# A change to a kernel

A Trainium2 kernel in raw Bass. Each change is traced through the code before it is run; then its result is given, and at the end why.

## The inputs

From the reference program:

~~~python
kernel_name = 'mk_gnn_ffn_d1_gnn_r32_8a2679'
~~~

The reference program's inputs, by name, type and shape:

~~~text
x: float32 [3125, 256]
src: int32 [53125]
dst: int32 [53125]
L0_gnn_W: float32 [256, 256]
L0_ffn_router_w: float32 [8, 256]
L0_ffn_w1: float32 [8, 256, 256]
L0_ffn_b1: float32 [8, 256]
L0_ffn_w2: float32 [8, 256, 256]
L0_ffn_b2: float32 [8, 256]
~~~

## The kernel

This version passes the check below. Parts that the changes do not touch are left out, as marked.

~~~python
import concourse.bass as bass
from concourse import mybir
from contextlib import ExitStack
F32 = mybir.dt.float32
F16 = mybir.dt.float16
I32 = mybir.dt.int32
U32 = mybir.dt.uint32
ALU = mybir.AluOpType
ACT = mybir.ActivationFunctionType
AXX = mybir.AxisListType.X
P = 128
def gnn_moe(nc, x, src, dst, W, router_w, w1, b1, w2, b2, out):
    N, D = x.shape
    E = src.shape[0]
    NE = router_w.shape[0]
    KD = D // P
    NT = -(-N // P)
# ... lines 18 to 27 left out
    SPT = GPT // SETW
# ... lines 29 to 32 left out
    NS = NT * SPT
    BT = 5
    NB = NT // BT
# ... lines 36 to 46 left out
    MAXR = -(-EP // WIN)
    EPS = 1e-5
    CONSTS = 14
    assert NT % BT == 0 and NB % 2 == 1 and EP >= E and KD == 2 and NT * P == NP
    ctx = ExitStack()
    with ctx:
        def sb(name, shape, dt):
            return ctx.enter_context(nc.sbuf_tensor(name, shape, dt))
        def sem(name):
            return ctx.enter_context(nc.semaphore(name))
        X = sb("X", [P, NT, D], F32)
        identf = sb("identf", [P, P], F32)
        identh = sb("identh", [P, P], F16)
        WT = sb("WT", [P, KD, D], F32)
# ... lines 61 to 65 left out
        emax = sb("emax", [P, 2, 2 * NE], F32)
        etop = sb("etop", [2 * NE, 4], F32)
        eexp = sb("eexp", [2 * NE, 2], I32)
        epow = sb("epow", [2 * NE, 4], I32)
        ediag = sb("ediag", [2 * NE, 4, 2 * NE], F32)
# ... lines 71 to 76 left out
        stats = sb("stats", [P, NT, 6], F32)
        mean = sb("mean", [P, NT], F32)
        rstd = sb("rstd", [P, NT], F32)
        lt1 = sb("lt1", [P, NT], F32)
        lt2 = sb("lt2", [P, NT], F32)
        xn = sb("xn", [P, 5, D], F32)
        xT = sb("xT", [P, 5, KD, P], F32)
        turned = (xT, xn[:].rearrange("p q (k n) -> p q k n", k=KD))
        Wsb = xT[:, 0:KD, :, :].rearrange("p h k n -> p h (k n)")
        rw = xT[0:NE, KD, :, :].rearrange("p k n -> p (k n)")
        b1s = xT[0:NE, KD + 1, :, :].rearrange("p k n -> p (k n)")
# ... lines 88 to 102 left out
        GT = 8
        REG = NP + P
# ... lines 105 to 108 left out
        MUL = BT * NE
# ... lines 110 to 113 left out
        wparts = half(NE * 2 * 2 * KD * D).rearrange("p (e o s w) -> p e o s w", e=NE, o=2, s=2)
        xn2 = half(2 * BT * D * 2).bitcast(F32).rearrange("p (t d) -> p t d", d=D)
# ... lines 116 to 125 left out
        def lay(base, first, end):
            at = [first]
            def piece(rows, shape, dt):
# ... lines 129 to 132 left out
                v = base[0:rows, at[0] // 2:(at[0] + size) // 2]
                at[0] += size
                assert at[0] <= end
# ... lines 136 to 164 left out
        wf = second[:, 0:2 * NE * 2 * KD * D].bitcast(F32).rearrange("p (e o w) -> p e o w", e=NE, o=2)
        wpass = arena[:, 0:2 * NE * 2 * KD * D].bitcast(F32).rearrange("p (e o w) -> p e o w", e=NE, o=2)
        assert NE * 2 * KD * D * 4 <= SECOND
# ... lines 168 to 179 left out
        moe = lay(arena, MOE, 2 * ARENA)
# ... lines 181 to 199 left out
        hot2 = moe(P, [BT, NE], F32)
        picked = moe(P, [BT, NE], F32)
        ranks = moe(P, [BT, NE], F32)
        hots16 = moe(P, [BT, NE], F16)
        carry = moe(P, [NE], F32)
        carry16 = moe(P, [2, NE], F16)
        m12 = moe(P, [4, BT], F32)
# ... lines 207 to 213 stand in the diff
        tsel2 = moe(P, [MT, NE], F32)
        tab = moe(P, [8, MT], F32)
        zrow = moe(P, [ROW // 2], I32)
        badI = moe(P, [MT], I32)
        infos = moe(P, [MT, 2], F32)
        otherI = moe(P, [MT], I32)
        samef = moe(P, [MT], F32)
        idxI = moe(P, [MT], I32)
        b1t = moe(P, [KD, MT], F32)
        spread = moe(P, [4, 2 * NE], F32)
# ... lines 224 to 237 left out
        roundsI = sb("roundsI", [1, 1], I32)
        gbase = sb("gbase", [P, NG], F32)
        keytab = sb("keytab", [P, NT, GROUP], F16)
        iotaf = sb("iotaf", [P, P], F32)
        iotah = sb("iotah", [P, P], F16)
        ones = sb("ones", [2 * NE, P], F32)
        zerosh = sb("zerosh", [P, P], F16)
# ... lines 245 to 250 stand in the diff
        ybuf = nc.dram_tensor("expert_rows", [2 * NP, D], F32, kind="Internal").ap()
        edge_table = nc.dram_tensor("edge_table", [TAB, 1], F32, kind="Internal").ap()
        s_pad = sem("pads_written")
        s_edges = sem("edges_loaded")
        s_x = sem("x_loaded")
        s_w = sem("small_weights_loaded")
        s_b2 = sem("output_biases_loaded")
        s_const = sem("constants_ready")
        s_v = sem("vector_chain")
# ... lines 260 to 278 left out
        s_var = sem("variance_ready")
        s_sum = sem("row_sums_ready")
        s_std = sem("std_ready")
# ... lines 282 to 299 left out
        s_cc = sem("counts_copied")
# ... lines 301 to 303 left out
        s_aa = sem("aggregates_added")
        s_window = sem("window_starts_seen")
        s_round_end = sem("round_done")
        s_vr = sem("vector_chain_in_rounds")
        s_stat = sem("tile_statistics_done")
        s_disp = [sem(f"chunks_dispatched_{u}") for u in range(RB)]
        s_xt = [sem(f"tile_rows_loaded_{u}") for u in range(XR)]
# ... lines 311 to 316 stand in the diff
        s_lg = sem("logits_in_psum")
        s_ex = sem("shifted_logits_ready")
        s_exd = sem("exponentials_ready")
        s_hs = sem("picked_experts_ready")
        s_rk = sem("ranks_in_psum")
        s_pos = sem("row_positions_ready")
        s_xup = sem("residual_rows_added")
        s_xhi = sem("first_row_parts_ready")
        s_xlo = sem("second_row_parts_ready")
# ... lines 326 to 328 left out
        s_erow = sem("largest_expert_weights_in_psum")
        s_epow = sem("powers_of_two_ready")
        s_espread = sem("powers_of_two_in_psum")
# ... lines 332 to 346 left out
        s_planes = [sem(f"expert_rows_loaded_{c}") for c in range(NB)]
# ... lines 348 to 352 left out
        CB = 4
# ... lines 354 to 356 left out
        AGR = NB * NT
# ... lines 358 to 360 left out
        SHIFT = BT + 1
        AFTER_SET = {1: 0, 3: 1, 5: 2, 7: 3}
        XUP = float(1 << 11)
        LAG = 2
        TABS = 13
# ... lines 366 to 369 left out
        EXPO = float(127 + 15 + 126 - (D.bit_length() - 1))
        def expert_values(engine, tensor, g, top):
            return nc.values_load_multi_w_load_instructions(
                tensor[0:1, g * GT:(g + 1) * GT], engines=(engine,), min_val=0, max_val=top,
                skip_runtime_bounds_check_because="the list of tiles is clamped where it is made")[1]
        def half_slot(q):
# ... lines 376 to 385 stand in the diff
            AHEAD = 2
            for q in range(AHEAD):
                rows(0, q)
            with eng.Fori(0, NT // 5 - 1) as i:
                for q in range(5):
                    n = q + AHEAD
# ... lines 392 to 397 left out
        def chunk_at(t):
            return ((t - SHIFT) // BT, (t - SHIFT) % BT) if t >= SHIFT else None
# ... lines 400 to 404 left out
        def _(sp):
# ... lines 406 to 417 left out
            for a in range(0, FULL, 6):
                sp.dma_start(X[:, a:a + 6, :],
                             x[a * P:(a + 6) * P, :].rearrange("(t p) c -> p t c", p=P)).then_inc(s_x, 16)
            cut = TAIL // 16 * 16
            sp.dma_start(X[0:cut, FULL, :], x[FULL * P:FULL * P + cut, :]).then_inc(s_x, 16)
            sp.dma_start(X[cut:TAIL, FULL, :], x[FULL * P + cut:N, :]).then_inc(s_x, 16)
# ... lines 424 to 428 left out
            for o, dram in enumerate((w1, w2)):
                for e in range(NE):
                    sp.dma_start(wpass[:, e, o, :].rearrange("p (k c) -> p k c", k=KD),
                                 dram[e, :, :].rearrange("(k p) c -> p k c", p=P)).then_inc(s_wpass, 16)
            sp.wait_ge(s_rounds, 1)
            R = sp.value_load(roundsI[0:1, 0:1], min_val=1, max_val=MAXR)
            with sp.Fori(0, R) as r:
                for t in range(NT):
                    sp.wait_ge(s_cc, r * NS + (t + 1) * SPT + CB)
# ... lines 438 to 441 left out
            sp.wait_ge(s_cnt, R * NS + CF)
            def load_expert(e):
                for o, dram in enumerate((w1, w2)):
                    sp.dma_start(wf[:, bass.ds(e, 1), o, :].rearrange("p a (k c) -> p (a k) c", k=KD),
# ... lines 446 to 449 left out
            sp.wait_ge(s_tabs, TABS)
# ... lines 451 to 457 left out
            ends = nc.values_load_multi_w_load_instructions(
                tailI[0:1, :], engines=(mybir.EngineType.SP,), min_val=0, max_val=NE * REG,
                skip_runtime_bounds_check_because="an expert has at most as many rows as there are nodes")[1]
# ... lines 461 to 463 left out
            for u in range(RB):
                sp.wait_ge(s_disp[u], 16 * 2 * BT * len(range(u, NB, RB)))
# ... lines 466 to 471 left out
            for g in range(NGR):
                at = expert_values(mybir.EngineType.SP, rowI, g, NE * REG)
                for u in range(GT // 2):
                    load_rows(g * GT + u, at[u])
                for u in range(0, GT, 2):
                    load_notes(sp, g * GT + u, at[u])
                for u in range(GT // 2, GT):
                    load_rows(g * GT + u, at[u])
# ... lines 480 to 483 left out
            for c in range(NB):
                sp.dma_start(yplanes[:, c * BT:(c + 1) * BT, :, :], planes[:, c * BT:(c + 1) * BT, :, :]).then_inc(s_planes[c], 16)
            for c in range(NB):
                sp.wait_ge(s_fin, (c + 1) * BT)
                n = BT if c < NB - 1 else BT - 1
                t = c * BT
                sp.dma_start(out[t * P:(t + n) * P, :].rearrange("(t p) c -> p t c", p=P),
                             X[:, t:t + n, :]).then_inc(s_out, 16)
            sp.dma_start(out[FULL * P:FULL * P + cut, :], X[0:cut, FULL, :]).then_inc(s_out, 16)
            sp.dma_start(out[FULL * P + cut:N, :], X[cut:TAIL, FULL, :]).then_inc(s_out, 16)
            sp.wait_ge(s_out, 16 * (NB + 2))
        @block.gpsimd
        def _(pool):
# ... lines 497 to 500 left out
            pool.memset(X[:, FULL, :], 0.0).then_inc(s_pad, 1)
            pool.sem_inc(s_hadd, HR)
            n = [0]
            def const(ins):
                n[0] += 1
                ins.then_inc(s_const, 1)
# ... lines 507 to 510 left out
            const(pool.memset(identf[:], 0.0))
            pool.wait_ge(s_const, n[0])
            const(pool.affine_select(out=identf[:], in_=identf[:], compare_op=ALU.not_equal, fill=1.0,
                                     base=0, pattern=[[-1, P]], channel_multiplier=1))
            const(pool.memset(ones[:], 1.0))
# ... lines 516 to 523 left out
            const(pool.tensor_copy(identh[:], identf[:]))
# ... lines 525 to 544 left out
            with pool.Fori(0, NT // 5) as i:
                for q in range(5):
                    t = i * 5 + q
                    pool.wait_ge(s_hself, t + 1 + HR)
                    xt = X[:, bass.ds(t, 1), :].rearrange("p o d -> p (o d)")
                    pool.tensor_tensor(xt, xt, hself[:, q, :], ALU.add).then_inc(s_hadd, 1)
            R = pool.value_load(roundsI[0:1, 0:1], min_val=1, max_val=MAXR)
            with pool.Fori(0, R) as r:
# ... lines 553 to 556 left out
            pool.wait_ge(s_wg, R * (16 * NH) + 16 * NH)
            pool.wait_ge(s_aa, R * AGR + AF)
# ... lines 559 to 561 left out
            def table(ins):
                k[0] += 1
                ins.then_inc(s_tabs, 1)
# ... lines 565 to 577 left out
            pool.wait_ge(s_tabs, k[0])
# ... lines 579 to 582 left out
            assert k[0] == TABS
            for c in range(NB):
                pool.wait_ge(s_xhi, (c + 1) * BT)
                pool.wait_ge(s_xlo, (c + 1) * BT)
# ... lines 587 to 593 left out
            for j in range(MT):
# ... lines 595 to 600 left out
                if j == 0:
                    pool.wait_ge(s_xlo, NT)
                if j < NT:
                    pool.tensor_scalar(X[:, j, :], X[:, j, :], xgain[:, j:j + 1], xshift[:, j:j + 1],
                                       ALU.mult, ALU.add).then_inc(s_xup, 1)
        @block.scalar
        def _(act):
            act.sem_inc(s_cc, CB)
# ... lines 609 to 613 left out
            act.activation(WT[:], bank[5][:, :].rearrange("p (k n) -> p k n", k=KD), ACT.Copy).then_inc(s_wTc, 1)
            act.activation(rwT[:], bank[6][:, 0:KD * NE].rearrange("p (k n) -> p k n", k=KD), ACT.Copy).then_inc(s_wTc, 1)
            act.activation(b1T[:], bank[6][:, 64:64 + KD * NE].rearrange("p (k n) -> p k n", k=KD),
                           ACT.Copy).then_inc(s_wTc, 1)
            act.wait_ge(s_x, 16 * (FULL // 6 + 2))
            for t in range(NT):
                act.wait_ge(s_sum, t + 1)
                act.activation(xn[:, t % 5, :], X[:, t, :], ACT.Copy, accum_out=lt1[:, t:t + 1]).then_inc(s_sum, 1)
            act.wait_ge(s_sum, NT + 5)
            act.activation(lt3[:], lt1[:], ACT.Copy, scale=-1.0 / D).then_inc(s_sum, 1)
            act.wait_ge(s_sum, NT + 6)
            for t in range(NT):
                act.wait_ge(s_sum, NT + t + 2)
                act.activation(xn[:, t % 5, :], X[:, t, :], ACT.Square, bias=lt3[:, t:t + 1],
                               accum_out=lt2[:, t:t + 1]).then_inc(s_sum, 1)
            act.wait_ge(s_wpass, 16 * 2 * NE)
            for o in range(2):
                for x in range(NE):
                    act.activation(wpass[:, x, o, :], wpass[:, x, o, :], ACT.Abs,
                                   accum_out=emax[:, 0, o * NE + x:o * NE + x + 1]).then_inc(s_emax, 1)
            act.wait_ge(s_sum, 2 * NT + 6)
            act.activation(lt1[:], lt2[:], ACT.Copy, scale=1.0 / D, bias=EPS).then_inc(s_var, 1)
            act.wait_ge(s_var, 1)
            act.activation(lt2[:], lt1[:], ACT.Sqrt).then_inc(s_std, 1)
            act.wait_ge(s_deg, 1)
            halves = bank[7][0:DL, 0:DH].rearrange("p (t h) -> p t h", h=2)
            for h in range(2):
                act.activation(deg[h * DL:(h + 1) * DL, :], halves[:, :, h], ACT.Sqrt, bias=1.0).then_inc(s_sqrt, 1)
            def copy_rows(i, q):
                act.wait_ge(s_tr, i * 5 + (q + 1 + HR))
                act.activation(xT[:, q, :, :], row_slot(q).rearrange("p (k n) -> p k n", k=KD),
                               ACT.Copy).then_inc(s_xT, 1)
            def copy_features(i, q):
                t = i * 5 + q
                act.wait_ge(s_rs, 1)
                act.wait_ge(s_h, t + 1)
                act.activation(H[:, 0, bass.ds(t, 1), :].rearrange("p o d -> p (o d)"), feat_slot(q),
                               ACT.Copy, scale=rsup[:, bass.ds(t, 1)])
                act.wait_ge(s_rs, 1)
# ... lines 653 to 658 stand in the diff
                    act.wait_ge(s_cnt, r * NS + (t * SPT + g + 1 + CF))
                    act.activation(CNT[:, t % 2, :].rearrange("p (a d) -> p a d", a=NT)[:, :, g * SD:(g + 1) * SD],
                                   bank[g % CB][:, 0:NT * SD].rearrange("p (a d) -> p a d", a=NT),
                                   ACT.Copy).then_inc(s_cc, 1)
            act.wait_ge(s_rounds, 1)
            R = act.value_load(roundsI[0:1, 0:1], min_val=1, max_val=MAXR)
# ... lines 665 to 680 stand in the diff
                for q in range(BT):
                    t = c * BT + q
                    act.activation(rows16[:, c % RB, q, 0:D], xn2[:, t % (2 * BT), :], ACT.Copy,
                                   scale=XUP).then_inc(s_xhi, 1)
            def exponentials(c):
                act.wait_ge(s_ex, c + 1)
                act.activation(probs[:], logits[:], ACT.Exp).then_inc(s_exd, 1)
            def first_parts(c):
                for n in HI[c]:
                    x, o = n // 2, n % 2
                    act.wait_ge(s_es, 1)
# ... lines 692 to 706 stand in the diff
            for u in range(RB):
                act.wait_ge(s_disp[u], 16 * 2 * BT * len(range(u, NB, RB)))
            rows_at = expert_values(mybir.EngineType.Activation, rowI, 0, NE * REG)
            for u in range(1, GT, 2):
                load_notes(act, u, rows_at[u])
            act.wait_ge(s_scal, 1)
            for j in range(MT):
# ... lines 714 to 716 left out
                for f in range(KD):
                    act.activation(hidf[:, j % 2, f * P:(f + 1) * P], bank[j % HB][:, f * P:(f + 1) * P], ACT.Gelu,
                                   bias=b1t[:, f, j:j + 1], scale=tab[:, 0, j:j + 1]).then_inc(s_gelu, 1)
# ... lines 720 to 722 left out
                act.activation(hid[:, j % HB, 0, :], hidf[:, j % 2, :], ACT.Copy,
                               scale=tab[:, 1, j:j + 1]).then_inc(s_hhi, 1)
# ... lines 725 to 731 left out
        def _(dve):
# ... lines 733 to 735 left out
            def link(ins):
                count[0] += 1
                ins.then_inc(s_v, 1)
                dve.wait_ge(s_v, count[0])
# ... lines 740 to 744 left out
            dve.tensor_reduce(chmax[:], eval_[:].rearrange("p (q e) -> p q e", q=EQ), AXX, ALU.max).then_inc(s_val, 1)
            L = EQ * P - 1
            link(dve.tensor_tensor(wide[0:EC, 0:L], fdst[:, 0:L], fdst[:, 1:L + 1], ALU.is_gt))
            link(dve.tensor_reduce(unsorted[:], wide[0:EC, 0:L], AXX, ALU.add))
# ... lines 749 to 755 left out
            for h in range(NH):
                link(dve.tensor_scalar(cmpb[:], bank[1][:, 0:NCH], thr[:, h:h + 1], None, ALU.is_lt))
                last = dve.tensor_reduce(cg[:, h:h + 1], cmpb[:], AXX, ALU.add)
# ... lines 759 to 761 left out
            dve.tensor_reduce(wmax[:, 0:1], Wsb.rearrange("p h c -> p (h c)"), AXX, ALU.max).then_inc(s_wmax, 1)
            dve.tensor_reduce(wmax[:, 1:2], Wsb.rearrange("p h c -> p (h c)"), AXX, ALU.min).then_inc(s_wmax, 1)
            dve.tensor_reduce(bmax[0:NE, 0:1], b1s, AXX, ALU.max)
            link(dve.tensor_reduce(bmax[0:NE, 1:2], b1s, AXX, ALU.min))
# ... lines 766 to 786 left out
            dve.tensor_reduce(wtop[:, 0:1], bank[3][0:1, 0:P], AXX, ALU.max)
            link(dve.tensor_reduce(wtop[:, 1:2], bank[3][0:1, P:2 * P], AXX, ALU.min))
# ... lines 789 to 804 left out
            link(dve.tensor_reduce(ng[:], grow[:], AXX, ALU.add))
# ... lines 806 to 815 left out
            link(dve.tensor_tensor(diff[:, 0:NG - 1], bound[:, 1:NG], bound[:, 0:NG - 1], ALU.subtract))
            o = NH * P
            dve.tensor_reduce(small[:, 0:1], diff[:, 0:NG - 1], AXX, ALU.max)
            link(dve.tensor_tensor(rowm[:, 0:EC - 1], bound[:, o:o + EC - 1], bound[:, o + EC + 1:o + 2 * EC], ALU.is_gt))
            dve.tensor_reduce(small[:, 1:2], rowm[:, 0:EC - 1], AXX, ALU.add)
            link(dve.tensor_reduce(small[:, 2:3], bound[:, o + 2 * EC:o + 3 * EC], AXX, ALU.add))
            link(dve.tensor_tensor(small[:, 3:4], small[:, 1:2], small[:, 2:3], ALU.add))
            link(dve.tensor_scalar(small[:, 4:5], small[:, 3:4], 0.0, float(EP), ALU.is_gt, ALU.mult))
            link(dve.tensor_tensor(small[:, 5:6], small[:, 4:5], small[:, 0:1], ALU.max))
            link(dve.tensor_scalar(kcmp[:], kwin[:], small[:, 5:6], None, ALU.is_lt))
            link(dve.tensor_reduce(small[:, 6:7], kcmp[:], AXX, ALU.add))
            link(dve.tensor_scalar(small[:, 7:8], small[:, 6:7], 1.0, None, ALU.max))
            dve.tensor_copy(roundsI[:], small[:, 7:8]).then_inc(s_rounds, 1)
            source_onehots(DCUT[2], NCH // DB)
# ... lines 830 to 846 stand in the diff
                xt = X[:, bass.ds(t, 1), :].rearrange("p o d -> p (o d)")
                dve.tensor_scalar(xn[:, q, :], xt, mean[:, bass.ds(t, 1)], rstd[:, bass.ds(t, 1)],
                                  ALU.subtract, ALU.mult).then_inc(s_xn, 1)
            def split_features(i, q):
                t = i * 5 + q
                dve.wait_ge(s_hself, t + 1 + HR)
                part = H[:, :, bass.ds(t, 1), :].rearrange("p s o d -> p s (o d)")
                dve.scalar_tensor_tensor(part[:, 1, :], feat_slot(q), rsup[:, bass.ds(t, 1)], part[:, 0, :],
                                         ALU.mult, ALU.subtract).then_inc(s_hc, 1)
            dve.wait_ge(s_var, 1)
            dve.tensor_scalar(mean[:], lt3[:], -1.0, None, ALU.mult)
            layernorm_root(0)
# ... lines 859 to 861 left out
            link(dve.reciprocal(rs[:], deg[:]))
# ... lines 863 to 872 left out
            R = dve.value_load(roundsI[0:1, 0:1], min_val=1, max_val=MAXR)
            KR = 6
            with dve.Fori(0, R) as r:
                def rlink(ins, n):
                    ins.then_inc(s_vr, 1)
# ... lines 878 to 887 left out
                rlink(dve.tensor_tensor(keyf[:], keywI[:], gbase[:], ALU.subtract), 4)
# ... lines 889 to 893 left out
                def onehots(t, s):
                    n = r * NS + t * SPT + (s + 1) * SPS
# ... lines 896 to 904 left out
                def accumulate(ab, c, q):
# ... lines 906 to 908 left out
                    dve.scalar_tensor_tensor(X[:, a, :], half_slot(n), rsdown[:, a:a + 1], X[:, a, :],
# ... lines 910 to 925 left out
                        accumulate(*chunk, 4)
                for t in range(NT, NT + SHIFT):
                    ab, c = chunk_at(t)
                    for q in range(BT):
                        accumulate(ab, c, q)
                    if ab == NB - 1:
# ... lines 932 to 952 stand in the diff
                for q in range(BT):
                    t = c * BT + q
                    dve.wait_ge(s_xhi, t + 1)
                    dve.scalar_tensor_tensor(rows16[:, c % RB, q, D:2 * D], xn2[:, t % (2 * BT), :], XUP,
                                             rows16[:, c % RB, q, 0:D], ALU.mult, ALU.subtract).then_inc(s_xlo, 1)
            def pick(c):
# ... lines 959 to 962 left out
                link(dve.tensor_reduce(m12[:, 0, :], probs[:], AXX, ALU.add))
                link(dve.reciprocal(m12[:, 1, :], m12[:, 0, :]))
                link(dve.tensor_tensor(probs[:], probs[:], wide8(m12[:, 1, :]), ALU.mult))
                link(dve.tensor_reduce(m12[:, 0, :], probs[:], AXX, ALU.max))
                link(dve.tensor_tensor(eq[:], probs[:], wide8(m12[:, 0, :]), ALU.is_equal))
                link(dve.tensor_tensor(eq[:], eq[:], rev8[:], ALU.mult))
                link(dve.tensor_reduce(m12[:, 2, :], eq[:], AXX, ALU.max))
# ... lines 970 to 972 left out
                link(dve.tensor_reduce(m12[:, 1, :], picked[:], AXX, ALU.max))
                link(dve.tensor_tensor(eq[:], picked[:], wide8(m12[:, 1, :]), ALU.is_equal))
                link(dve.tensor_tensor(eq[:], eq[:], rev8[:], ALU.mult))
                link(dve.tensor_reduce(m12[:, 2, :], eq[:], AXX, ALU.max))
                link(dve.tensor_tensor(hot2[:], rev8[:], wide8(m12[:, 2, :]), ALU.is_equal))
                link(dve.tensor_tensor(picked[:], hot1[:], hot2[:], ALU.add))
                if c == NB - 1:
# ... lines 980 to 983 left out
                link(dve.reciprocal(m12[:, 3, :], m12[:, 2, :]))
# ... lines 985 to 987 left out
                link(dve.tensor_reduce(counts[:, 0, :], picked[:].rearrange("p q e -> p e q"), AXX, ALU.add))
                link(dve.tensor_tensor(carry[:], carry[:], counts[:, 0, :], ALU.add))
                dve.tensor_copy(carry16[:, (c + 1) % 2, :], carry[:]).then_inc(s_hs, 1)
            def place(c):
                dve.wait_ge(s_rk, c + 1)
                rk = bank[6][:, c * MUL:(c + 1) * MUL].rearrange("p (q e) -> p q e", e=NE)
                link(dve.tensor_tensor(ranks[:], rk, eoff[:], ALU.add))
                if c == NB - 1:
# ... lines 996 to 998 left out
                with nc.allow_low_precision(reason="sums of one exact integer and zeros"):
                    dve.tensor_reduce(posI[:, c * BT:(c + 1) * BT, 0], eq[:], AXX, ALU.add)
                    dve.tensor_reduce(posI[:, c * BT:(c + 1) * BT, 1], ranks[:], AXX, ALU.add).then_inc(s_pos, 1)
            def second_parts(pieces):
                for n in pieces:
                    x, o = n // 2, n % 2
                    dve.wait_ge(s_ew, 16 * 2 * NE)
                    dve.wait_ge(s_whi, n + 1)
                    dve.scalar_tensor_tensor(wparts[:, x, o, 1, :], wf[:, x, o, :],
                                             spread[:, 0, x + o * NE:x + o * NE + 1], wparts[:, x, o, 0, :],
# ... lines 1009 to 1015 stand in the diff
                link(dve.tensor_scalar(etop[:, 2:4], etop[:, 2:4], -1.0, EXPO1, ALU.mult, ALU.add))
                link(dve.tensor_scalar(etop[:, 0:2], etop[:, 2:4], 253.0, float(1 << 23), ALU.min, ALU.mult))
                link(dve.tensor_scalar(etop[:, 2:4], etop[:, 0:2], -1.0, 254.0 * (1 << 23), ALU.mult, ALU.add))
                link(dve.tensor_copy(epow[:], etop[:]))
                for c in range(4):
                    last = dve.tensor_scalar(ediag[:, c, :], identf[0:2 * NE, 0:2 * NE], epow[:, c:c + 1].bitcast(F32),
                                             None, ALU.mult)
# ... lines 1023 to 1048 stand in the diff
            link(dve.tensor_tensor(tiles[0:1, :], n[0:1, :], eoff[0:1, 0, :], ALU.add))
            dve.tensor_copy(tailI[:], tiles[0:1, :]).then_inc(s_tail, 1)
            dve.wait_ge(s_tail, 1)
            link(dve.tensor_scalar(tiles, n, float(P - 1), None, ALU.add))
            link(dve.tensor_copy(countsI[:], tiles))
            link(dve.tensor_scalar(countsI[:], countsI[:], 7, None, ALU.arith_shift_right))
            link(dve.tensor_copy(tiles, countsI[:]))
# ... lines 1056 to 1060 left out
            link(dve.tensor_reduce(ej, tsel[:], AXX, ALU.add))
            link(dve.tensor_tensor(tsel[:], tsel[:], per_tile(tiles), ALU.mult))
            link(dve.tensor_reduce(first, tsel[:], AXX, ALU.add))
            link(dve.tensor_tensor(first, jtab[:], first, ALU.subtract))
# ... lines 1065 to 1071 left out
            def select(out, val):
                link(dve.tensor_tensor(tsel2[:], tsel[:], per_tile(val), ALU.mult))
                link(dve.tensor_reduce(out, tsel2[:], AXX, ALU.add))
            link(dve.tensor_tensor(tsel[:], elist[:], per_expert(ej), ALU.is_equal))
            select(first, n)
            link(dve.tensor_tensor(cnt, first, cnt, ALU.subtract))
# ... lines 1078 to 1081 left out
            select(hu, spread[:, 1, 0:NE])
# ... lines 1083 to 1087 left out
            def read_notes(g):
                at = slice(g * GT, (g + 1) * GT)
                dve.wait_ge(s_inf[g], 16 * GT)
                link(dve.tensor_tensor(samef[:, at], infos[:, at, 1], ej[:, at], ALU.is_equal))
                link(dve.tensor_scalar(otherI[:, at], samef[:, at], -1.0, 1.0, ALU.mult, ALU.add))
                link(dve.tensor_tensor(idxI[:, at], infos[:, at, 0].bitcast(I32), otherI[:, at], ALU.add))
                dve.tensor_tensor(idxI[:, at], idxI[:, at], badI[:, at], ALU.bitwise_or).then_inc(s_idx2, 1)
            def second_hidden(j):
                dve.wait_ge(s_hhi, j + 1)
                dve.scalar_tensor_tensor(hid[:, j % HB, 1, :], hidf[:, j % 2, :], tab[:, 1, j:j + 1],
                                         hid[:, j % HB, 0, :], ALU.mult, ALU.subtract).then_inc(s_hlo, 1)
# ... lines 1099 to 1116 left out
            for c in range(NB):
                dve.wait_ge(s_planes[c], 16)
                for q in range(BT):
                    t = c * BT + q
                    dve.wait_ge(s_xup, t + 1)
                    link(dve.scalar_tensor_tensor(X[:, t, :], yplanes[:, t, 0, :], cw[:, t, 0:1], X[:, t, :],
                                                  ALU.mult, ALU.add))
                    dve.scalar_tensor_tensor(X[:, t, :], yplanes[:, t, 1, :], cw[:, t, 1:2], X[:, t, :],
                                             ALU.mult, ALU.add).then_inc(s_fin, 1)
        @block.tensor
        def _(pe):
            mm = pe.matmul
# ... lines 1129 to 1133 left out
            for q in range(EQ):
                last = mm(bank[0][0:1, q * EC:(q + 1) * EC], chmax[:, q:q + 1], identf[0:EC, 0:EC], start=True, stop=True)
            last.then_inc(s_row, 1)
            for q in range(EQ):
                last = pe.transpose(bank[2][:, q * EC:(q + 1) * EC], fsrc[:, q * P:(q + 1) * P], identf[0:EC, 0:EC])
            last.then_inc(s_srcT, 1)
            pe.wait_ge(s_mrow, 1)
            mm(bank[1][:, 0:NCH], ones[0:1, :], rowp[:], start=True, stop=True).then_inc(s_mb, 1)
            pe.wait_ge(s_w, 48)
            for k in range(KD):
                for h in range(KD):
                    pe.transpose(bank[5][:, k * D + h * P:k * D + (h + 1) * P], Wsb[:, h, k * P:(k + 1) * P], identf[:])
            for k in range(KD):
                pe.transpose(bank[6][:, k * NE:(k + 1) * NE], rw[:, k * P:(k + 1) * P], identf[0:NE, 0:NE])
                last = pe.transpose(bank[6][:, 64 + k * NE:64 + (k + 1) * NE], b1s[:, k * P:(k + 1) * P], identf[0:NE, 0:NE])
            last.then_inc(s_wT, 1)
            pe.wait_ge(s_wmax, 2)
            for m in range(2):
                last = mm(bank[3][0:1, m * P:(m + 1) * P], wmax[:, m:m + 1], identf[:], start=True, stop=True)
            last.then_inc(s_wrow, 1)
            mm(bank[7][0:DL, 0:DH], zerosh[:, 0:DL], zerosh[:, 0:DH], start=True, stop=False)
            def degrees(first, end):
                for b in range(first, end):
                    pe.wait_ge(s_hots, b + 1)
                    for c in range(DB):
                        last = mm(bank[7][0:DL, 0:DH], srclows[:, b % DR, c, :], srchighs[:, b % DR, c, :],
# ... lines 1160 to 1163 left out
            mm(bank[4][:, 0:2], ones[0:1, :], wpow[:].bitcast(F32), start=True, stop=True).then_inc(s_wb, 1)
            degrees(DCUT[0], DCUT[1])
            pe.wait_ge(s_start, 1)
            for h in range(NH):
                last = mm(bank[h // 4][0:1, h % 4 * P:(h % 4 + 1) * P], start[:, h:h + 1], identf[:], start=True, stop=True)
            for n, col in enumerate((fdst[:, EQ * P - 1:EQ * P], fdst[:, 0:1], unsorted[:])):
                last = mm(bank[2][0:1, n * EC:(n + 1) * EC], col, identf[0:EC, 0:EC], start=True, stop=True)
            last.then_inc(s_strow, 1)
            degrees(DCUT[1], NCH // DB)
            mm(bank[7][0:DL, 0:DH], zerosh[:, 0:DL], zerosh[:, 0:DH], start=False, stop=True).then_inc(s_deg, 1)
            def transpose_rows(base, i, q):
                pe.wait_ge(s_xn, base * NT + i * 5 + (q + 1))
                for k in range(KD):
                    last = pe.transpose(row_slot(q)[:, k * P:(k + 1) * P], xn[:, q, k * P:(k + 1) * P], identf[:])
# ... lines 1178 to 1181 left out
            def features(i, q):
                pe.wait_ge(s_xT, i * 5 + (q + 1))
                for k in range(KD):
                    last = mm(feat_slot(q), xT[:, q, k, :], WT[:, k, :], start=(k == 0), stop=(k == KD - 1))
# ... lines 1186 to 1190 left out
            def aggregate(r, ab, c, q):
                n = ab * NT + c * BT + q
                pe.wait_ge(s_aa, r * AGR + (n + 1))
                for j in range(BT):
                    d = ab * BT + j
                    for s in range(2):
                        last = mm(half_slot(n), AT[:, d % (2 * BT), c * BT + q, :], H[:, s, d, :],
# ... lines 1198 to 1203 left out
            def step(r, t):
                chunk = chunk_at(t)
                if t < NT:
                    for g in range(SPT):
# ... lines 1208 to 1210 left out
                        pe.wait_ge(s_cc, r * NS + n)
                        for w in range(SETW):
                            last = mm(bank[g % CB][:, 0:NT * SD].rearrange("p (a d) -> p a d", a=NT)[:, :, w * GROUP:(w + 1) * GROUP],
# ... lines 1214 to 1218 left out
                            if chunk[1] == 0 and q == 0:
                                block_ready(r, chunk[0])
                            aggregate(r, *chunk, q)
                    if chunk:
                        aggregate(r, *chunk, BT - 1)
                else:
                    if chunk[1] == 0:
# ... lines 1226 to 1231 stand in the diff
                pe.wait_ge(s_wg, r * (16 * NH) + 16 * NH)
                pe.wait_ge(s_cc, r * NS + CB)
                for h in range(NH):
                    n = min(P, NG - h * P)
                    last = pe.transpose(bank[2 + h // 4][:, h % 4 * P:h % 4 * P + n], wrows[0:n, h, :], identf[0:n, 0:n])
# ... lines 1237 to 1260 stand in the diff
                base = bank[6][:, c * MUL:(c + 1) * MUL]
                flat = hots16[:].rearrange("p q e -> p (q e)")
                mm(base, tri[:], flat, start=True, stop=False)
                for d in range(1, BT):
                    mm(base[:, d * NE:MUL], ones16[:], flat[:, 0:MUL - d * NE], start=False, stop=False)
# ... lines 1266 to 1282 stand in the diff
            mm(bank[7][:, 256:256 + NE], ones16[:], carry16[:, NB % 2, :], start=True, stop=True).then_inc(s_ct, 1)
            PARTS = ((0, 0), (0, 1), (1, 0))
            pe.wait_ge(s_list, 1)
            pe.wait_ge(s_wlo, 2 * NE)
            expert = {}
            def hidden(j):
                if j % GT == 0:
# ... lines 1290 to 1294 left out
                for f in range(KD):
                    for k in range(KD):
                        for a, (sw, sx) in enumerate(PARTS):
                            last = mm(bank[j % HB][:, f * P:(f + 1) * P],
                                      wparts[:, bass.ds(expert[j], 1), 0, sw, k * D + f * P:k * D + (f + 1) * P].rearrange("p e w -> p (e w)"),
                                      xts[:, j % XR, sx * KD + k, :],
                                      start=(k == 0 and a == 0), stop=(k == KD - 1 and a == 2))
                last.then_inc(s_hid, 1)
            def outputs(j):
# ... lines 1304 to 1306 left out
                for k in range(KD):
                    for a, (sh, sw) in enumerate(PARTS):
                        last = mm(bank[3 + j % 4][:, 0:D], hid[:, j % HB, sh, k * P:(k + 1) * P],
                                  wparts[:, bass.ds(expert[j], 1), 1, sw, k * D:(k + 1) * D].rearrange("p e w -> p (e w)"),
                                  start=(k == 0 and a == 0), stop=(k == KD - 1 and a == 2))
# ... lines 1312 to 1334 left out
~~~

## The check

Each version is built for the chip and then run in the instruction-level simulator with its race detector on. The run must end, and the outputs must be finite and agree with the reference within bounds. A version can fail by a data race, a semaphore race, a deadlock, NaN or inf, wrong values, a read of memory that it has not written, or a refusal by the build. The simulator fills memory that was never written with NaN and refuses most reads of bytes that still belong to an earlier tile.

## Change 1, to the kernel above

~~~diff
--- before.py
+++ after.py
@@ -207,7 +207,6 @@
         posI = moe(P, [NT, 2], I32)
         cw = moe(P, [NT, 2], F32)
         xgain = moe(P, [NT], F32)
-        xshift = moe(P, [NT], F32)
         counts = moe(P, [4, NE], F32)
         countsI = moe(P, [NE], I32)
         tsel = moe(P, [MT, NE], F32)
@@ -245,6 +244,7 @@
         rwT = sb("rwT", [P, KD, NE], F32)
         b1T = sb("b1T", [P, KD, NE], F32)
         lt3 = sb("lt3", [P, NT], F32)
+        xshift = sb("xshift", [P, NT], F32)
         done = sb("done", [1, 1], F32)
         bank = [ctx.enter_context(nc.psum_tensor(f"bank{i}", [P, 512], F32)) for i in range(8)]
         xs = nc.dram_tensor("dispatched_rows", [NE * REG + P, ROW // 2], I32, kind="Internal").ap()
@@ -311,6 +311,15 @@
         s_inf = [sem(f"tile_notes_loaded_{g}") for g in range(NGR)]
         s_ret = [sem(f"expert_rows_returned_{u}") for u in range(YR)]
         s_tabs = sem("expert_tables_ready")
+        s_norm = sem("row_shifts_ready")
+        s_evar = sem("early_variances_ready")
+        s_estd = sem("early_std_ready")
+        s_enorm = sem("early_row_shifts_ready")
+        s_en = sem("early_normalised_rows_ready")
+        s_etr = sem("early_row_transposes_in_psum")
+        s_exT = sem("early_row_transposes_copied")
+        s_elg = sem("early_logits_in_psum")
+        s_ev = sem("early_vector_chain")
         s_n2 = sem("second_normalised_rows_ready")
         s_tr2 = sem("second_row_transposes_in_psum")
         s_xT2 = sem("second_row_transposes_copied")
@@ -376,10 +385,13 @@
             return bank[4 + q % 4][:, 0:D]
         def row_slot(q):
             return bank[q][:, 0:D]
-        def turn_slot(c, q):
-            return bank[q][:, c % 2 * D:(c % 2 + 1) * D]
+        POWB = 0
+        EB = 2
+        EARLY = EB * BT
+        def turn_slot(t):
+            return bank[t % 2 if t < EARLY else (0, 1, 4)[(t - EARLY) % 3]][:, 0:D]
         def logit_slot(c):
-            return bank[7 - 2 * (c % 2)][:, c * MUL:(c + 1) * MUL]
+            return bank[(2, 3, 7, 5, 7)[c]][:, c * MUL:(c + 1) * MUL]
         def feat_slot(q):
             return bank[q][:, D:2 * D]
         def feature_loop(eng, rows, features):
@@ -653,6 +665,23 @@
                 act.wait_ge(s_hadd, t + 1)
                 act.activation(hself[:, q, :], feat_slot(q), ACT.Copy, scale=rs2[:, bass.ds(t, 1)]).then_inc(s_hself, 1)
             feature_loop(act, copy_rows, copy_features)
+            def normalise_rows(t, ready):
+                act.activation(xn2[:, t % (2 * BT), :], X[:, t, :], ACT.Identity, bias=xshift[:, t:t + 1],
+                               scale=rstd[:, t:t + 1]).then_inc(ready, 1)
+            def copy_turned_rows(t, ready):
+                act.activation(turned[t // BT % 2][:, t % BT, :, :], turn_slot(t).rearrange("p (k n) -> p k n", k=KD),
+                               ACT.Copy).then_inc(ready, 1)
+            def early_chunk(r, c):
+                at = slice(c * BT, (c + 1) * BT)
+                act.wait_ge(s_evar, r * EB + (c + 1))
+                act.activation(lt2[:, at], lt1[:, at], ACT.Sqrt).then_inc(s_estd, 1)
+                act.wait_ge(s_enorm, r * EB + (c + 1))
+                for t in range(c * BT, (c + 1) * BT):
+                    normalise_rows(t, s_en)
+            def early_copies(r, c):
+                for t in range(c * BT, (c + 1) * BT):
+                    act.wait_ge(s_etr, r * EARLY + (t + 1))
+                    copy_turned_rows(t, s_exT)
             def copy_counts(r, t):
                 act.wait_ge(s_at[t % 2], r * (16 * PER[t % 2]) + transposed(t))
                 for g in range(SPT):
@@ -665,16 +694,30 @@
             with act.Fori(0, R) as r:
                 for t in range(NT):
                     copy_counts(r, t)
-            act.wait_ge(s_var, 2)
-            act.activation(lt2[:], lt1[:], ACT.Sqrt).then_inc(s_std, 1)
+                early_chunk(r, 0)
+                early_chunk(r, 1)
+                early_copies(r, 0)
+                early_copies(r, 1)
+            act.wait_ge(s_tabs, TABS)
+            act.wait_ge(s_en, R * EARLY)
+            def late_root():
+                act.wait_ge(s_var, 2)
+                act.activation(lt2[:, EARLY:NT], lt1[:, EARLY:NT], ACT.Sqrt).then_inc(s_std, 1)
+                act.wait_ge(s_norm, 1)
+            def normalise_chunk(c):
+                for q in range(BT):
+                    t = c * BT + q
+                    if t - 2 * BT >= EARLY:
+                        act.wait_ge(s_tr2, t - 2 * BT - EARLY + 1)
+                    act.wait_ge(s_xlo, t - 2 * BT + 1)
+                    normalise_rows(t, s_n2)
             def copy_turned(c):
                 for q in range(BT):
                     t = c * BT + q
-                    act.wait_ge(s_tr2, t + 1)
-                    if c >= 2:
-                        act.wait_ge(s_lg, c - 1)
-                    act.activation(turned[c % 2][:, q, :, :], turn_slot(c, q).rearrange("p (k n) -> p k n", k=KD),
-                                   ACT.Copy).then_inc(s_xT2, 1)
+                    act.wait_ge(s_tr2, t - EARLY + 1)
+                    if c - 2 >= EB:
+                        act.wait_ge(s_lg, c - 1 - EB)
+                    copy_turned_rows(t, s_xT2)
             def first_rows(c):
                 if c >= RB:
                     act.wait_ge(s_disp[c % RB], 16 * 2 * BT * (c // RB))
@@ -692,15 +735,18 @@
                     act.wait_ge(s_ew, 16 * 2 * NE)
                     act.activation(wparts[:, x, o, 0, :], wf[:, x, o, :], ACT.Copy,
                                    scale=spread[:, 0, x + o * NE:x + o * NE + 1]).then_inc(s_whi, 1)
-            copy_turned(0)
             first_rows(0)
-            copy_turned(1)
             for c in range(NB):
                 exponentials(c)
+                if c + 1 < NB:
+                    if c + 1 >= EB:
+                        act.wait_ge(s_n2, (c + 2 - EB) * BT)
+                    first_rows(c + 1)
+                if c == 0:
+                    late_root()
                 if c + 2 < NB:
+                    normalise_chunk(c + 2)
                     copy_turned(c + 2)
-                if c + 1 < NB:
-                    first_rows(c + 1)
                 first_parts(c)
             act.wait_ge(s_list, 1)
             act.wait_ge(s_zero, 16 * ZEROS)
@@ -830,17 +876,35 @@
             def layernorm_root(base):
                 dve.wait_ge(s_std, base + 1)
                 link(dve.reciprocal(rstd[:], lt2[:]))
-            def layernorm_second(R):
+            def variances(at, chain):
+                me, mo, ve, vo = (stats[:, at, c] for c in (1, 4, 2, 5))
+                dve.tensor_tensor(lt1[:, at], me, mo, ALU.add)
+                chain(dve.tensor_tensor(lt2[:, at], me, mo, ALU.subtract))
+                dve.tensor_scalar(mean[:, at], lt1[:, at], 0.5, None, ALU.mult)
+                dve.tensor_tensor(rstd[:, at], ve, vo, ALU.add)
+                chain(dve.scalar_tensor_tensor(lt3[:, at], lt2[:, at], 0.25, lt2[:, at], ALU.mult, ALU.mult))
+                chain(dve.scalar_tensor_tensor(lt2[:, at], rstd[:, at], 1.0 / D, lt3[:, at], ALU.mult, ALU.add))
+                return dve.tensor_scalar(lt1[:, at], lt2[:, at], EPS, None, ALU.add)
+            def early_statistics(r, c):
+                links = [0]
+                def chain(ins):
+                    links[0] += 1
+                    ins.then_inc(s_ev, 1)
+                    dve.wait_ge(s_ev, r * (EB * 4) + (c * 4 + links[0]))
+                at = slice(c * BT, (c + 1) * BT)
+                dve.wait_ge(s_stat, r * NT + (c + 1) * BT)
+                variances(at, chain).then_inc(s_evar, 1)
+                dve.wait_ge(s_estd, r * EB + (c + 1))
+                chain(dve.reciprocal(rstd[:, at], lt2[:, at]))
+                dve.scalar_tensor_tensor(xshift[:, at], mean[:, at], -1.0, rstd[:, at], ALU.mult, ALU.mult).then_inc(s_enorm, 1)
+            def late_statistics(R):
+                at = slice(EARLY, NT)
                 dve.wait_ge(s_stat, R * NT)
-                me, mo, ve, vo = (stats[:, :, c] for c in (1, 4, 2, 5))
-                dve.tensor_tensor(lt1[:], me, mo, ALU.add)
-                link(dve.tensor_tensor(lt2[:], me, mo, ALU.subtract))
-                dve.tensor_scalar(mean[:], lt1[:], 0.5, None, ALU.mult)
-                dve.tensor_tensor(rstd[:], ve, vo, ALU.add)
-                link(dve.scalar_tensor_tensor(lt3[:], lt2[:], 0.25, lt2[:], ALU.mult, ALU.mult))
-                link(dve.scalar_tensor_tensor(lt2[:], rstd[:], 1.0 / D, lt3[:], ALU.mult, ALU.add))
-                dve.tensor_scalar(lt1[:], lt2[:], EPS, None, ALU.add).then_inc(s_var, 1)
-                layernorm_root(1)
+                variances(at, link).then_inc(s_var, 1)
+                dve.wait_ge(s_std, 2)
+                link(dve.reciprocal(rstd[:, at], lt2[:, at]))
+                dve.scalar_tensor_tensor(xshift[:, at], mean[:, at], -1.0, rstd[:, at], ALU.mult, ALU.mult).then_inc(s_norm, 1)
+                dve.tensor_scalar(xgain[:], rstd[:], 1.0, None, ALU.add)
             def normalise(base, i, q):
                 t = i * 5 + q
                 dve.wait_ge(s_tr, base * NT + t + 1)
@@ -932,21 +996,17 @@
                         dve.wait_ge(s_aa, r * AGR + (ab * NT + (c + 1) * BT + AF))
                         for q in range(BT):
                             dve.bn_stats(stats[:, c * BT + q, :], X[:, c * BT + q, :]).then_inc(s_stat, 1)
+                        if c < EB:
+                            early_statistics(r, c)
             dve.wait_ge(s_round_end, 1)
-            layernorm_second(R)
             dve.wait_ge(s_tabs, TABS)
             wide8 = lambda a: a.unsqueeze(2).to_broadcast([P, BT, NE])
-            def normalise_chunk(c):
-                for q in range(BT):
-                    t = c * BT + q
-                    if c >= 2:
-                        dve.wait_ge(s_tr2, t - 2 * BT + 1)
-                        dve.wait_ge(s_xhi, t - 2 * BT + 1)
-                    dve.tensor_scalar(xn2[:, t % (2 * BT), :], X[:, t, :], mean[:, t:t + 1], rstd[:, t:t + 1],
-                                      ALU.subtract, ALU.mult).then_inc(s_n2, 1)
             def shift_logits(c):
                 lg = logit_slot(c).rearrange("p (q e) -> p q e", e=NE)
-                dve.wait_ge(s_lg, c + 1)
+                if c < EB:
+                    dve.wait_ge(s_elg, R * EB)
+                else:
+                    dve.wait_ge(s_lg, c + 1 - EB)
                 link(dve.tensor_reduce(m12[:, 0, :], lg, AXX, ALU.max))
                 dve.tensor_tensor(logits[:], lg, wide8(m12[:, 0, :]), ALU.subtract).then_inc(s_ex, 1)
             def second_rows(c):
@@ -1009,7 +1069,7 @@
                                              ALU.mult, ALU.subtract).then_inc(s_wlo, 1)
             def weight_powers():
                 dve.wait_ge(s_erow, 1)
-                link(dve.tensor_reduce(etop[:, 0:1], bank[6][0:2 * NE, 0:P], AXX, ALU.max))
+                link(dve.tensor_reduce(etop[:, 0:1], bank[POWB][0:2 * NE, 0:P], AXX, ALU.max))
                 link(dve.scalar_tensor_tensor(etop[:, 1:2], etop[:, 0:1], float(D), bmax[:, 0:1], ALU.mult, ALU.add))
                 link(dve.tensor_scalar(eexp[:], etop[:, 0:2].bitcast(I32), 23, None, ALU.arith_shift_right))
                 link(dve.tensor_copy(etop[:, 2:4], eexp[:]))
@@ -1023,26 +1083,21 @@
                 last.then_inc(s_epow, 1)
             def spread_powers():
                 dve.wait_ge(s_espread, 1)
-                link(dve.tensor_copy(spread[:], bank[6][:, 256:256 + 4 * 2 * NE].rearrange("p (c e) -> p c e", c=4)))
+                link(dve.tensor_copy(spread[:], bank[POWB][:, 256:256 + 4 * 2 * NE].rearrange("p (c e) -> p c e", c=4)))
                 dve.tensor_tensor(ydown[:], spread[:, 3, 0:NE], spread[:, 2, NE:2 * NE], ALU.mult)
                 dve.tensor_scalar(gdown[:], spread[:, 2, 0:NE], 1.0 / XUP, None, ALU.mult).then_inc(s_es, 1)
             link(dve.tensor_scalar(live[:], lane[:], float(TAIL), None, ALU.is_lt))
             link(dve.tensor_scalar(dead[:], live[:], -1.0e6, 1.0e6, ALU.mult, ALU.add))
-            normalise_chunk(0)
-            dve.tensor_scalar(xgain[:], rstd[:], 1.0, None, ALU.add)
-            link(dve.scalar_tensor_tensor(xshift[:], mean[:], -1.0, rstd[:], ALU.mult, ALU.mult))
-            normalise_chunk(1)
-            weight_powers()
             for c in range(NB):
                 shift_logits(c)
                 second_rows(c)
-                if c == 0:
-                    spread_powers()
                 pick(c)
                 second_parts(LO[c])
                 place(c)
-                if c + 2 < NB:
-                    normalise_chunk(c + 2)
+                if c == 0:
+                    late_statistics(R)
+                    weight_powers()
+                    spread_powers()
             dve.wait_ge(s_ct, 1)
             n, tiles, ends = (counts[:, i, :] for i in range(3))
             link(dve.tensor_copy(n, bank[7][:, 256:256 + NE]))
@@ -1226,6 +1281,27 @@
                         block_ready(r, chunk[0])
                     for q in range(BT):
                         aggregate(r, *chunk, q)
+            def turn_tile(t, ready):
+                for k in range(KD):
+                    last = pe.transpose(turn_slot(t)[:, k * P:(k + 1) * P], xn2[:, t % (2 * BT), k * P:(k + 1) * P], identf[:])
+                last.then_inc(ready, 1)
+            def route_tile(t):
+                c, q = t // BT, t % BT
+                for k in range(KD):
+                    last = mm(logit_slot(c)[:, q * NE:(q + 1) * NE], turned[c % 2][:, q, k, :], rwT[:, k, :],
+                              start=(k == 0), stop=(k == KD - 1))
+                return last
+            def early_turn(r, c):
+                for t in range(c * BT, (c + 1) * BT):
+                    pe.wait_ge(s_en, r * EARLY + (t + 1))
+                    if t >= 2:
+                        pe.wait_ge(s_exT, r * EARLY + (t - 1))
+                    turn_tile(t, s_etr)
+            def early_route(r, c):
+                for t in range(c * BT, (c + 1) * BT):
+                    pe.wait_ge(s_exT, r * EARLY + (t + 1))
+                    last = route_tile(t)
+                last.then_inc(s_elg, 1)
             pe.wait_ge(s_hc, NT + HR)
             R = pe.value_load(roundsI[0:1, 0:1], min_val=1, max_val=MAXR)
             with pe.Fori(0, R) as r:
@@ -1237,24 +1313,25 @@
                 last.then_inc(s_wt, 1)
                 for t in range(NT + SHIFT):
                     step(r, t)
+                    if t == NT + SHIFT - 3:
+                        pe.wait_ge(s_cc, r * NS + (NS + CB))
+                        early_turn(r, 0)
+                    if t == NT + SHIFT - 2:
+                        early_route(r, 0)
+                        early_turn(r, 1)
+                early_route(r, 1)
             pe.wait_ge(s_round_end, 1)
             pe.wait_ge(s_tabs, TABS)
             def turn_rows(c):
-                for q in range(BT):
-                    t = c * BT + q
-                    pe.wait_ge(s_n2, t + 1)
-                    if c:
-                        pe.wait_ge(s_xT2, t - BT + 1)
-                    for k in range(KD):
-                        last = pe.transpose(turn_slot(c, q)[:, k * P:(k + 1) * P], xn2[:, t % (2 * BT), k * P:(k + 1) * P], identf[:])
-                    last.then_inc(s_tr2, 1)
+                for t in range(c * BT, (c + 1) * BT):
+                    pe.wait_ge(s_n2, t - EARLY + 1)
+                    if t - EARLY >= 3:
+                        pe.wait_ge(s_xT2, t - EARLY - 2)
+                    turn_tile(t, s_tr2)
             def route(c):
-                for q in range(BT):
-                    t = c * BT + q
-                    pe.wait_ge(s_xT2, t + 1)
-                    for k in range(KD):
-                        last = mm(logit_slot(c)[:, q * NE:(q + 1) * NE], turned[c % 2][:, q, k, :], rwT[:, k, :],
-                                  start=(k == 0), stop=(k == KD - 1))
+                for t in range(c * BT, (c + 1) * BT):
+                    pe.wait_ge(s_xT2, t - EARLY + 1)
+                    last = route_tile(t)
                 last.then_inc(s_lg, 1)
             def rank(c):
                 pe.wait_ge(s_hs, 2 * c + 1)
@@ -1266,17 +1343,15 @@
                 mm(base.rearrange("p (q e) -> p q e", e=NE), ones16[:],
                    carry16[:, c % 2, :].unsqueeze(1).to_broadcast([P, BT, NE]), start=False, stop=True).then_inc(s_rk, 1)
             pe.wait_ge(s_emax, 2 * NE)
-            mm(bank[6][0:2 * NE, 0:P], emax[:, 0, :], identf[:], start=True, stop=True).then_inc(s_erow, 1)
-            turn_rows(0)
-            route(0)
-            turn_rows(1)
-            pe.wait_ge(s_epow, 1)
-            mm(bank[6][:, 256:256 + 8 * NE], ones[:], ediag[:].rearrange("p c e -> p (c e)"),
-               start=True, stop=True).then_inc(s_espread, 1)
+            mm(bank[POWB][0:2 * NE, 0:P], emax[:, 0, :], identf[:], start=True, stop=True).then_inc(s_erow, 1)
             for c in range(NB):
-                if c + 1 < NB:
+                if c + 1 < NB and c + 1 >= EB:
                     route(c + 1)
                 rank(c)
+                if c == 0:
+                    pe.wait_ge(s_epow, 1)
+                    mm(bank[POWB][:, 256:256 + 8 * NE], ones[:], ediag[:].rearrange("p c e -> p (c e)"),
+                       start=True, stop=True).then_inc(s_espread, 1)
                 if c + 2 < NB:
                     turn_rows(c + 2)
             pe.wait_ge(s_hs, 2 * NB)
~~~

### Trace

1. The diff, hunk by hunk:
 - `xshift` moves from `moe` to its own `sb`.
 - Nine semaphores are added.
 - `turn_slot(t)` becomes banks 0/1 for t<10, then banks 0, 1, 4 in turn, columns 0:256. `logit_slot` uses banks 2, 3, 7, 5, 7. `POWB = 0`.
 - Scalar gains `normalise_rows`, `early_chunk`, `early_copies`, `late_root`. It writes `xn2`, `turned` and `lt2`.
 - Vector's `layernorm_second` is split into `early_statistics` and `late_statistics`, and its `normalise_chunk` is gone.
 - Weight powers move from bank 6 to bank 0 and run after `place(0)`.
 - Tensor turns and routes chunks 0 and 1 inside the round. The `ediag` matmul moves behind `rank(0)`.

2. Sizes. The logit tuple has five entries, so NB=5, NT=25, EARLY=10, SHIFT=6. Steps t=26..30 are aggregate chunks (4,0)..(4,4). Additional growth is one [P,25] fp32 tile, 100 bytes per partition, which is small.

3. Is the early vector chain counted right? `variances` calls `chain` three times and the reciprocal makes four. `r * (EB * 4) + (c * 4 + links[0])` gives 1..4 for c=0, 5..8 for c=1, and 9 first in round 1. `s_stat` advances NT per round, so r*25+5 and r*25+10 are right. `mean` reads `lt1` after the chained `lt2` write, which follows `lt1` on the strict FIFO. Counts close.

4. Can the round hang? Vector at t=26 waits `s_estd`. Scalar needs only the counts and `s_evar` for it. Vector at t=27 gives `s_evar` 2. Tensor reaches `early_turn(r, 0)` after step 28, when both chunks' statistics can be finished without it. It waits `s_exT` from t=2, and `early_copies(r, 0)` follows `early_chunk(r, 1)`, whose needs are already issued. `early_route` then sees all ten copies. No cycle appears.

5. Early PSUM use. `pe.wait_ge(s_cc, r * NS + (NS + CB))` has every count copied out of banks 0..3 before banks 0/1 are turned. The waits on `s_exT` at t-1 free the bank two tiles back. The next round's matmuls follow `early_route(r, 1)`, which waited for the last copy. Logits of non-final rounds are overwritten in banks 2/3 before use; the last round's remain. This closes.

6. Next-round reuse of `rstd`, `xshift`, `xn2`, `turned`. Vector's second-round statistics follow aggregates that Tensor issues after waiting `s_en` and `s_exT` of the former round, so Scalar's reads are finished. Scalar saw all `s_etr` before rewriting `xn2`. Whether `xn2` shares arena bytes with live round data depends on `half` and the tile layout, which are left out; nothing is concluded there.

7. Late `xn2` slots. For t=10..19 Scalar waits `s_xlo` t-9, which covers the second parts; Scalar itself made the first parts that Vector waited for. For t=20, t-10=10 gives `s_tr2` ≥ 1, the turn of t=10, in the same slot. `first_rows(2)` waits `s_n2` ≥ 5 and `first_rows(4)` waits ≥ 15, both produced one iteration before. Right.

8. Could `second_parts(LO[0])` hang now that `spread_powers` is after `place(0)`? The lists are left out. In the former code `first_parts(0)` followed `copy_turned(2)`, which needed Vector's `normalise_chunk(2)`, itself after `second_parts(LO[0])`. A nonempty `LO[0]` would have hung that passing version, so it is empty.

9. Late order. Scalar's `late_root` waits `s_var` 2 from `late_statistics`. Vector waits `s_std` 2, then makes `s_norm` 1. Vector then runs `weight_powers`, where `s_erow` was given before the loop. Tensor after `rank(0)` waits `s_epow`. Nothing in that chain needs Vector to go past its place. `xgain` and `xshift` precede later `s_xlo` increments on the in-order Vector, and GpSimd waits `s_xlo` NT. Closed.

10. Bank 0 before the loop: `mm(bank[POWB][0:2 * NE, 0:P], ...)` follows the last early copy, and Vector reads it before `s_epow`, for which Tensor waits. Closed.

11. Bank 0 after that. Tensor at c=0 issues `mm(bank[POWB][:, 256:256 + 8 * NE], ones[:], ...)` with `s_espread`, then `turn_rows(2)`. For t=10, `turn_slot(10)` is `(0, 1, 4)[0]`, bank 0, columns 0:256. Vector, released by `s_espread`, runs `dve.tensor_copy(spread[:], bank[POWB][:, 256:256 + 4 * 2 * NE]...)` over the same bank and all partitions. Does any wait put the copy before the transpose?

12. `turn_rows(2)` waits `pe.wait_ge(s_n2, 1)`; for t=10 the `s_xT2` wait is skipped since 0 < 3. `s_n2` 1 is Scalar's row 10, which needs `s_norm` 1 and `s_xlo` 1. Both are given by Vector before `weight_powers`, so before the spread copy. The copy's own signal is `s_es`, through the later `gdown`, and of the other engines only Scalar waits for it, in `first_parts`, after `copy_turned(2)`. Tensor never waits for it before t=10. Nor does t=13, again bank 0: its wait is `s_xT2` 1, a Scalar copy that also does not depend on `s_es`. The two accesses are unordered.

13. Does disjointness of columns save it? The Trainium skill's page on PSUM says a Tensor write and a Vector read on one bank and quadrant at once collide even at disjoint columns, and the guard must be by bank. The former code had the powers in bank 6, whose next writer `rank(0)` waited on `s_hs`, after the copy. Timing also favours overlap: Scalar can normalise row 10 during the long `weight_powers` chain, so the transpose may start right behind the spread matmul, just when Vector begins to read. Scalar's later read of bank 0 for the turned rows is likewise unordered with the copy.

14. Remaining banks: turn bank 4 is free after `s_round_end`. Bank 7 logits of chunk 4 follow Vector's read of chunk 2, since `route(4)` comes after `rank(2)`. In the routing loop bank 6 now has ranks only.

15. The single fault found is the unordered Tensor write and Vector read in bank 0 around the spread powers. It is present on every build of this order and met in the first iteration of the expert routing. Values would probably be right in the simulator, since columns do not overlap, so the race detector's bank conflict is the expected first failure.

Verdict before the run: it fails with a data race (chance of passing: 7 in 100).

### Result

The version failed with a data race.

~~~text
PsumBankConflict: PSUM bank conflict (core 0): DVE READ(bank0) and the earlier PE WRITE(bank0) both use PSUM bank 0, partitions 0-31, and nothing orders them: the earlier instruction is PE instruction #2655 and engine DVE is only synchronized with PE instructions through #2653.
Prior Instruction I-10728 :  PE Matmult out=[dt.float32@bank0_set+128:[[512, 128], [1, 128]]] in=[dt.float32@identf_set:[[128, 128], [1, 128]], dt.float32@arena_set+8320:[[28800, 128], [1, 128]]] start_tensor_calc=True stop_tensor_calc=True is_transpose=True tile_size=(128, 128) tile_position=(0, 0)  update:S[second_row_transposes_in_psum]++1
Current Instruction I-5380 : DVE TensorCopy wait:S[powers_of_two_in_psum]>=1 out=[dt.float32@arena_set+25105:[[28800, 128], [1, 64]]] in=[dt.float32@bank0_set+256:[[512, 128], [1, 64]]]  update:S[vector_chain]++1
~~~

## Trying a fix

Steps 11 and 12 found this. The DVE TensorCopy at `bank0_set+256` is the `spread` copy in `spread_powers`; PE #2655, at `bank0_set+128`, fits the k=1 transpose of t=10. DVE is ordered only through #2653, which fits the spread matmul. Tensor needs a wait on `s_es`.

~~~diff
--- before.py
+++ after.py
@@ -1353,4 +1353,5 @@
                     mm(bank[POWB][:, 256:256 + 8 * NE], ones[:], ediag[:].rearrange("p c e -> p (c e)"),
                        start=True, stop=True).then_inc(s_espread, 1)
+                    pe.wait_ge(s_es, 1)
                 if c + 2 < NB:
                     turn_rows(c + 2)
~~~

`s_es` comes from `gdown`, after the linked copy out of bank 0, so `turn_rows(2)` and every later turn in that bank follow the read. Vector needs only `s_erow` and `s_espread` on that path, both given earlier by Tensor, so no cycle forms. The copy is Vector's last printed use of bank 0 before the later expert work. The remaining risk is a second fault in left-out lines, such as `xn2` sharing arena bytes with data still live in a round. Chance of passing: 82 in 100.

The patched version passed the check.

The run confirms that the wait orders the accesses and makes no deadlock; the patched version was not run on a chip. It cures the fault, but holds back all of `turn_rows(2)`, tiles in banks 1 and 4 included. `POWB` in a bank outside the turns is another place to mend, but only where that bank's other uses are ordered against both powers matmuls and Vector's reads of them: banks 2 and 3, for example, hold the early logits then. "Vector needs only `s_erow` and `s_espread`" holds for `weight_powers` and `spread_powers` alone: ahead of them on its queue Vector also waits, among others, for `s_rk` 1 and `s_std` 2, both met before `s_epow`.

## Why change 1 failed

The Trainium skill's PSUM page sets the rule: two engines need an order per bank × quadrant, whatever the columns. By that page a chip would be harmed when the accesses overlap: `PSUM_COLLISION`, with wrong data read. In the older kernel the copy stood before `pick(0)`, so the `s_hs` 1 that bank 6's next writer awaited came after it.

The trace in hindsight. The forecast was right. Steps 11 to 13 decided it: tile 10 in bank 0, released by signals given before the copy. The message confirms bank 0 and the pair.

Step 4 is false in "`early_route` then sees all ten copies": `early_route(r, 0)` waits up to `r * EARLY + 5`, and only `early_route(r, 1)` reaches 10. Its no-cycle finding stands.

Step 6 left the placement of `xn2` open. Step 14's "free after `s_round_end`" rests on a left-out increment. Step 8 inferred the left-out `LO[0]` from the older order. The pass of the patched version shows that none of these three fails the simulator's check.

To carry over. When a change rotates PSUM banks for one stage and moves another stage's scratch bank or its reader, list every use by bank and quadrant, whatever the columns, and find what orders each use against those of the other engines. Here the missing order was from Vector's read to Tensor's next write.
